# General aggregation path for arbitrary edge order: vector-engine body, Pool-made helper tables, and the path selection flag

A Trainium2 kernel in raw Bass, reviewed for correctness before it was run.

## The reference

~~~python
import numpy as np
import jax
import jax.numpy as jnp
def _softmax(x, axis=-1):
    return jax.nn.softmax(x, axis=axis)
def _gelu(x):
    return jax.nn.gelu(x, approximate=True)
def _silu(x):
    return jax.nn.silu(x)
def _sigmoid(x):
    return jax.nn.sigmoid(x)
def _layernorm(x, axis=-1, eps=1e-05):
    m = jnp.mean(x, axis=axis, keepdims=True)
    v = jnp.var(x, axis=axis, keepdims=True)
    return (x - m) / jnp.sqrt(v + eps)
def _scatter_add(tgt, idx, src, axis=0):
    return tgt.at[idx].add(src)
def _segment_sum(src, seg, n):
    return jax.ops.segment_sum(src, seg, n)
kernel_name = 'mk_gnn_preln_d2_gnn_r8_0d15dd'
def setup_inputs(seed: int=0):
    np.random.seed(seed)
    _w = jnp.asarray
    def _rec_inputs():
        import jax
        import jax.numpy as jnp
        _gk = jax.random.key(seed)
        x = -0.0002117 + 1 * jax.random.normal(jax.random.fold_in(_gk, 1), (6250, 512), jnp.float32)
        _s = jax.random.randint(jax.random.fold_in(_gk, 2), (50000,), 0, 6250, jnp.int32)
        _d = jax.random.randint(jax.random.fold_in(_gk, 3), (50000,), 0, 6250, jnp.int32)
        _loop = jnp.arange(6250, dtype=jnp.int32)
        src = jnp.concatenate([_s, _d, _loop])
        dst = jnp.concatenate([_d, _s, _loop])
        _o = jnp.argsort(dst, stable=True)
        src = src[_o]
        dst = dst[_o]
        edge_weight = jax.random.uniform(jax.random.fold_in(_gk, 12), (106250,), jnp.float32, 0.0, 0.999998)
        return (x, src, dst, edge_weight)
    x, src, dst, edge_weight = _rec_inputs()
    def _L0_gnn_setup():
        import jax, jax.numpy as jnp
        import numpy as np
        N_NODES = 6250
        N_EDGES = 100000
        D_IN = 512
        D_OUT = 512
        key = jax.random.key(seed)
        k1, k2, k3, k4, k5 = jax.random.split(key, 5)
        x = jax.random.normal(k1, (N_NODES, D_IN), dtype=jnp.float32)
        weight = jax.random.normal(k2, (D_IN, D_OUT), dtype=jnp.float32) * (1.0 / np.sqrt(D_IN))
        edge_weight = jax.random.uniform(k3, (N_EDGES,), dtype=jnp.float32)
        edge_src = jax.random.randint(k4, (N_EDGES,), 0, N_NODES, dtype=jnp.int32)
        edge_dst = jax.random.randint(k5, (N_EDGES,), 0, N_NODES, dtype=jnp.int32)
        return {'x': x, 'weight': weight, 'edge_weight': edge_weight, 'edge_src': edge_src, 'edge_dst': edge_dst}
    _L0_gnn_all = _L0_gnn_setup()
    _L0_gnn_in = {k: v for k, v in _L0_gnn_all.items() if k in ('weight',)}
    del _L0_gnn_all
    def _L1_gnn_setup():
        import jax, jax.numpy as jnp
        import numpy as np
        N_NODES = 6250
        D = 512
        N_EDGES = 200000
        key = jax.random.key(seed)
        ks = jax.random.split(key, 5)
        x = jax.random.normal(ks[0], (N_NODES, D), dtype=jnp.float32)
        W = jax.random.normal(ks[1], (D, D), dtype=jnp.float32) * (1.0 / np.sqrt(D))
        b = jnp.zeros((D,), dtype=jnp.float32)
        edge_weight = jax.random.uniform(ks[2], (N_EDGES,), dtype=jnp.float32)
        edge_src = jax.random.randint(ks[3], (N_EDGES,), 0, N_NODES, dtype=jnp.int32)
        edge_dst = jax.random.randint(ks[4], (N_EDGES,), 0, N_NODES, dtype=jnp.int32)
        return {'x': x, 'W': W, 'b': b, 'edge_weight': edge_weight, 'edge_src': edge_src, 'edge_dst': edge_dst}
    _L1_gnn_all = _L1_gnn_setup()
    _L1_gnn_in = {k: v for k, v in _L1_gnn_all.items() if k in ('W', 'b')}
    del _L1_gnn_all
    return {'x': x, 'src': src, 'dst': dst, 'edge_weight': edge_weight, 'L0_gnn_weight': _L0_gnn_in['weight'], 'L1_gnn_W': _L1_gnn_in['W'], 'L1_gnn_b': _L1_gnn_in['b']}
def reference(x, src, dst, edge_weight, L0_gnn_weight, L1_gnn_W, L1_gnn_b):
    import jax
    import jax.numpy as jnp
    def _L0_gnn_ref(x, weight, edge_weight, edge_src, edge_dst):
        import jax, jax.numpy as jnp
        import numpy as np
        N_NODES = 6250
        N_EDGES = 100000
        D_IN = 512
        D_OUT = 512
        support = jnp.matmul(x, weight)
        msgs = support[edge_src] * edge_weight[:, None]
        output = jax.ops.segment_sum(msgs, edge_dst, num_segments=N_NODES)
        return output
    def _L1_gnn_ref(x, W, b, edge_weight, edge_src, edge_dst):
        import jax, jax.numpy as jnp
        import numpy as np
        N_NODES = 6250
        D = 512
        N_EDGES = 200000
        support = x @ W
        msgs = support[edge_src] * edge_weight[:, None]
        agg = jax.ops.segment_sum(msgs, edge_dst, num_segments=x.shape[0])
        gc_out = agg + b
        return jax.nn.relu(gc_out) + x
    h = jnp.maximum(_layernorm(x, axis=-1), 0.0)
    x = x + _L0_gnn_ref(h, L0_gnn_weight, edge_weight, src, dst)
    h = jnp.maximum(_layernorm(x, axis=-1), 0.0)
    x = x + _L1_gnn_ref(h, L1_gnn_W, L1_gnn_b, edge_weight, src, dst)
    return x
_drawn_inputs = setup_inputs
def setup_inputs(seed=0):
    import zlib
    import numpy as np
    out = dict(_drawn_inputs(seed))
    spreads = {'L1_gnn_b': (0.0, 0.708)}
    factors = {}
    for name, (base, spread) in spreads.items():
        noise = np.random.default_rng([zlib.crc32(name.encode()), seed]).standard_normal(out[name].shape)
        drawn = base * np.exp(spread * noise) if base else spread * noise
        out[name] = jnp.asarray(drawn.astype(out[name].dtype))
    for name, factor in factors.items():
        out[name] = (out[name] * factor).astype(out[name].dtype)
    return out
~~~

## The kernel before

This version passed the check below.

~~~python
import numpy as np
import concourse.bass as bass
from concourse import mybir
from contextlib import ExitStack
def gnn_kernel(nc, x, src, dst, edge_weight, w_first, w_second, bias, out):
    f32, bf16, f16, i32 = mybir.dt.float32, mybir.dt.bfloat16, mybir.dt.float16, mybir.dt.int32
    ALU = mybir.AluOpType
    ACT = mybir.ActivationFunctionType
    AX = mybir.AxisListType
    P = 128
    N, D = x.shape
    E = src.shape[0]
    KD = D // P
    TILES = -(-N // P)
    REST = N - (TILES - 1) * P
    REAL = -(-E // P)
    GC, GB = 4, 4
    BLOCK = GC * GB
    BLOCKS = 2 * -(-REAL // (2 * BLOCK))
    CHUNKS = BLOCKS * BLOCK
    GROUPS = BLOCKS * GB
    PADS = CHUNKS * P - E
    NAT = -(-REAL // P)
    WIN = 42
    LAG = 6
    LATE = TILES - (BLOCKS - LAG)
    COLS = TILES * P + WIN
    NOWHERE = float(1 << 20)
    SCALE = 2048.0
    EPS = 1e-5
    START = 8
    LN = 3
    STEPS = (TILES - 1) // LN
    assert STEPS % 2 == 0 and STEPS * LN == TILES - 1 and LATE == 3 and BLOCKS % 2 == 0 and LAG % 2 == 0
    ctx = ExitStack()
    with ctx:
        def sb(name, shape, dt):
            return ctx.enter_context(nc.sbuf_tensor(name, shape, dt))
        def sem(name):
            return ctx.enter_context(nc.semaphore(name))
        h_dram = [nc.dram_tensor(f"h{l}_dram", (N, 2 * D), f16, kind="Internal").ap() for l in range(2)]
        y_dram = nc.dram_tensor("y_dram", (N, D), f32, kind="Internal").ap()
        sum_dram = nc.dram_tensor("sum_dram", (N + P, D), f32, kind="Internal").ap()
        aggT = sb("aggT", [P, KD, COLS], f32)
        rows = sb("rows", [P, BLOCK, 2 * D], f16)
        idxT = sb("idxT", [P, CHUNKS + BLOCK], i32)
        dstT = sb("dstT", [P, CHUNKS], f32)
        wT = sb("wT", [P, CHUNKS], f32)
        relT = sb("relT", [P, CHUNKS], bf16)
        w3 = sb("w3", [P, CHUNKS, 3], bf16)
        idx_now = sb("idx_now", [P, 2, BLOCK], i32)
        wmat = sb("wmat", [P, 2, KD, D], f32)
        ident = sb("ident", [P, P], f32)
        fold = sb("fold", [P, WIN], f32)
        row0 = sb("row0", [P, P], f32)
        iota_w = sb("iota_w", [P, WIN], bf16)
        ones = sb("ones", [P, 1], f32)
        zero = sb("zero", [P, 1], f32)
        eps = sb("eps", [P, 1], f32)
        low = sb("low", [1, GROUPS], f32)
        base_i = sb("base_i", [1, GROUPS], i32)
        early = sb("early", [1, GROUPS], f32)
        counts = sb("counts", [P, 3], f32)
        flag_f = sb("flag_f", [1, 2], f32)
        flag_i = sb("flag_i", [1, 1], i32)
        stats = sb("stats", [P, 2, LN, 6], f32)
        mv = sb("mv", [P, 2, LN, 2], f32)
        std = sb("std", [P, 2, LN], f32)
        rstd = sb("rstd", [P, 2, LN], f32)
        shift = sb("shift", [P, 2, LN], f32)
        scratch = sb("scratch", [P, 3 * 2 * LN * D], f32)
        z = 2 * LN * D
        ln_x = scratch[:, 0:z].rearrange("p (b t d) -> p b t d", b=2, t=LN)
        ln_h = scratch[:, z:2 * z].rearrange("p (b t d) -> p b t d", b=2, t=LN)
        ln_pair = scratch[:, 2 * z:3 * z].bitcast(f16).rearrange("p (b t d) -> p b t d", b=2, t=LN)
        at = [0]
        def part(words):
            at[0] += words
            assert at[0] <= 3 * z
            return scratch[:, at[0] - words:at[0]]
        xt = part(2 * D).rearrange("p (b d) -> p b d", b=2)
        ht = part(2 * D).rearrange("p (b d) -> p b d", b=2)
        pair_words = part(2 * D)
        pair = pair_words.bitcast(f16).rearrange("p (b d) -> p b d", b=2)
        out_t = pair_words.rearrange("p (b d) -> p b d", b=2)
        stage = part(2 * D).rearrange("p (b k n) -> p b k n", b=2, k=KD)
        agg = part(2 * D).rearrange("p (b d) -> p b d", b=2)
        hot3 = part(4 * GC * P // 2).bitcast(bf16).rearrange("p (b c m) -> p b c m", b=4, c=GC)
        hot = part(2 * GC * WIN // 2).bitcast(bf16).rearrange("p (b c j) -> p b c j", b=2, c=GC)
        bias_t = part(D)
        dst_b, eq, eqw, below = (part(P) for _ in range(4))
        col = part(8)
        gen_idx, gen_to = (part(1).bitcast(i32) for _ in range(2))
        temp = rows[:, :, :].rearrange("p a b -> p (a b)").bitcast(f32)
        w_nat = NAT * P
        def table(k):
            return temp[:, k * w_nat:(k + 1) * w_nat].rearrange("p (g e) -> p g e", g=NAT)
        src_nat, dst_nat = table(0).bitcast(i32), table(1).bitcast(i32)
        nat_f = [table(2), table(3), table(4)]
        rel_f = temp[:, 5 * w_nat:5 * w_nat + CHUNKS]
        rem = temp[:, 6 * w_nat:6 * w_nat + CHUNKS]
        junk = temp[:, 7 * w_nat:7 * w_nat + CHUNKS]
        ps = ctx.enter_context(nc.psum_tensor("ps", [P, 8, D], f32))
        turned = [ps[:, 2 * k:2 * k + 2, :].rearrange("p a b -> p (a b)") for k in range(3)]
        s_const = sem("constants_made")
        s_fill = sem("tables_filled")
        s_tab = sem("edge_tables_loaded")
        s_conv = sem("tables_as_float")
        s_turn = sem("tables_turned")
        s_dstT = sem("dst_table_ready")
        s_base = sem("bases_spread")
        s_cnt = sem("counts_ready")
        s_tot = sem("totals_ready")
        s_flag = sem("flag_ready")
        s_link = sem("vector_chain")
        s_wld = sem("weights_loaded")
        s_zero = sem("sums_zeroed")
        s_lnx = [sem(f"ln_x_loaded{b}") for b in range(2)]
        s_lnst = [sem(f"ln_pair_stored{b}") for b in range(2)]
        s_lnmv = sem("ln_moments")
        s_lnsd = sem("ln_std")
        s_lnsh = sem("ln_shift")
        s_lnh = sem("ln_h")
        s_lnlo = sem("ln_remainder")
        s_index_go = sem("pool_may_gather")
        s_aggr_go = sem("vector_may_aggregate")
        s_idx = sem("indices_staged")
        s_rows = [sem(f"rows_gathered{b}") for b in range(GB)]
        s_hot = sem("onehot_made")
        s_hot3 = sem("weights_in_place")
        s_sum = sem("group_summed")
        s_evac = sem("sum_copied")
        s_fold = sem("group_folded")
        s_add = sem("group_added")
        s_stage = sem("tile_staged")
        s_clear = sem("tile_cleared")
        s_proj = sem("tile_projected")
        s_x1 = sem("residual_added")
        s_mv = sem("tile_moments")
        s_std = sem("tile_std")
        s_shift = sem("tile_shift")
        s_h = sem("tile_h")
        s_pair = sem("tile_pair")
        s_out = sem("tile_out")
        s_ld = [[sem(f"tile_loaded{l}{b}") for b in range(2)] for l in range(2)]
        s_hst = [sem(f"h_stored{b}") for b in range(2)]
        s_yst = [sem(f"y_stored{b}") for b in range(2)]
        s_ost = [sem(f"out_stored{b}") for b in range(2)]
        g_link = sem("g_vector_chain")
        g_zero = sem("g_zero_tile")
        g_zst = sem("g_sums_cleared")
        g_idx = sem("g_index_copied")
        g_rows = sem("g_rows_gathered")
        g_dstb = sem("g_dst_spread")
        g_row = sem("g_dst_row")
        g_eq = sem("g_matrix_ready")
        g_sum = sem("g_chunk_summed")
        g_msg = sem("g_chunk_copied")
        g_sc = sem("g_chunk_added")
        g_ld = sem("g_tile_loaded")
        g_tr = sem("g_tile_turned")
        block = ctx.enter_context(nc.Block())
        wm = [w_first, w_second]
        def whole(t):
            return t * P, (REST if isinstance(t, int) and t == TILES - 1 else P)
        def node_rows(ap, t):
            n0, n = whole(t)
            return ap[bass.ds(n0, n), :]
        @block.sync
        def _(sp):
            xg = x[0:STEPS * LN * P, :].rearrange("(s t p) d -> s p t d", t=LN, p=P)
            hg = h_dram[0][0:STEPS * LN * P, :].rearrange("(s t p) d -> s p t d", t=LN, p=P)
            def ln_store(step, b, n):
                sp.wait_ge(s_lnlo, n)
                sp.dma_start(hg[step] if isinstance(step, int) else
                             hg[bass.ds(step, 1)].rearrange("s p t d -> (s p) t d"),
                             ln_pair[:, b]).then_inc(s_lnst[b], 16)
            def ln_load(step, b):
                sp.dma_start(ln_x[:, b], xg[step] if isinstance(step, int) else
                             xg[bass.ds(step, 1)].rearrange("s p t d -> (s p) t d")).then_inc(s_lnx[b], 16)
            ln_load(0, 0)
            ln_load(1, 1)
            with sp.Fori(0, STEPS // 2 - 1) as j:
                for b in range(2):
                    sp.wait_ge(s_lnh, 2 * j + b + 1)
                    ln_load(2 * j + b + 2, b)
                    ln_store(2 * j + b, b, 2 * j + b + 1)
            sp.wait_ge(s_lnh, STEPS - 1)
            sp.dma_start(ln_x[0:REST, 0, 0, :], x[N - REST:N, :]).then_inc(s_lnx[0], 16)
            ln_store(STEPS - 2, 0, STEPS - 1)
            ln_store(STEPS - 1, 1, STEPS)
            sp.wait_ge(s_lnlo, STEPS + 1)
            sp.dma_start(h_dram[0][N - REST:N, :], ln_pair[0:REST, 0, 0, :]).then_inc(s_lnst[0], 16)
            sp.wait_ge(s_lnst[0], 16 * (STEPS // 2 + 1))
            sp.wait_ge(s_lnst[1], 16 * (STEPS // 2))
            def load(l, t, b):
                n0, n = whole(t)
                sp.dma_start(xt[0:n, b, :], node_rows(x if l == 0 else y_dram, t)).then_inc(s_ld[l][b], 16)
            def store_first(t, b, k):
                n0, n = whole(t)
                sp.wait_ge(s_pair, START + t + 1)
                sp.dma_start(node_rows(h_dram[1], t), pair[0:n, b, :]).then_inc(s_hst[b], 16)
                sp.dma_start(node_rows(y_dram, t), xt[0:n, b, :]).then_inc(s_yst[b], 16)
                sp.wait_ge(s_yst[b], 16 * k)
            def store_second(t, b):
                n0, n = whole(t)
                sp.wait_ge(s_out, t + 1)
                sp.dma_start(node_rows(out, t), out_t[0:n, b, :]).then_inc(s_ost[b], 16)
            for l in range(2):
                load(l, 0, 0)
                load(l, 1, 1)
                if l == 0:
                    sp.dma_start(bias_t, bias.rearrange("(a d) -> a d", a=1).to_broadcast([P, D])).then_inc(s_wld, 16)
                with sp.Fori(0, TILES // 2 - 1) as j:
                    for b in range(2):
                        if l == 0:
                            store_first(2 * j + b, b, j + 1)
                        else:
                            store_second(2 * j + b, b)
                        load(l, 2 * j + b + 2, b)
                for t in range(TILES - 3, TILES):
                    b = t % 2
                    if l == 0:
                        store_first(t, b, t // 2 + 1)
                    else:
                        store_second(t, b)
                    if t == TILES - 3:
                        load(l, TILES - 1, 0)
                for b in range(2):
                    total = 16 * (TILES // 2 + 1 - b)
                    if l == 0:
                        sp.wait_ge(s_hst[b], total)
                        sp.wait_ge(s_yst[b], total)
                    else:
                        sp.wait_ge(s_ost[b], total)
        @block.gpsimd
        def _(pool):
            nc.gpsimd.memset(ident[:, :], 0.0).then_inc(s_const, 1)
            nc.gpsimd.memset(fold[:, :], 0.0).then_inc(s_const, 1)
            nc.gpsimd.memset(row0[:, :], 0.0).then_inc(s_const, 1)
            pool.wait_ge(s_const, 3)
            nc.gpsimd.affine_select(out=ident[:, :], in_=ident[:, :], compare_op=ALU.not_equal, fill=1.0,
                                    base=0, pattern=[[-1, P]], channel_multiplier=1).then_inc(s_const, 1)
            for k in range(3):
                nc.gpsimd.affine_select(out=fold[:, :], in_=fold[:, :], compare_op=ALU.not_equal,
                                        fill=1.0 / SCALE, base=-k * WIN, pattern=[[-1, WIN]],
                                        channel_multiplier=1).then_inc(s_const, 1)
                pool.wait_ge(s_const, 5 + k)
            nc.gpsimd.affine_select(out=row0[:, :], in_=row0[:, :], compare_op=ALU.not_equal, fill=1.0,
                                    base=0, pattern=[[0, P]], channel_multiplier=1).then_inc(s_const, 1)
            nc.gpsimd.iota(iota_w[:, :], pattern=[[1, WIN]], base=0, channel_multiplier=0,
                           allow_small_or_imprecise_dtypes=True).then_inc(s_const, 1)
            nc.gpsimd.iota(low[:, :], pattern=[[P, BLOCKS], [0, GB]], base=-(LAG - 2) * P, channel_multiplier=0,
                           allow_small_or_imprecise_dtypes=True).then_inc(s_const, 1)
            nc.gpsimd.memset(aggT[:, :, :], 0.0).then_inc(s_zero, 1)
            pool.wait_ge(s_flag, 1)
            flag = pool.value_load(flag_i[0:1, 0:1], min_val=0, max_val=1)
            def h_ready(l):
                for b in range(2):
                    if l == 0:
                        pool.wait_ge(s_lnst[b], 16 * (STEPS // 2 + 1 - b))
                    else:
                        pool.wait_ge(s_hst[b], 16 * (TILES // 2 + 1 - b))
            def before_indexed():
                pool.sem_inc(s_index_go, 1)
            with pool.If(flag == 1):
                for l in range(2):
                    if l == 1:
                        pool.wait_ge(s_idx, BLOCKS + 1)
                    nc.gpsimd.tensor_copy(idx_now[:, 0, :], idxT[:, 0:BLOCK]).then_inc(s_idx, 1)
                    h_ready(l)
                    with pool.Fori(0, BLOCKS // 2) as i:
                        for m in range(2):
                            bl = 2 * i + m
                            pool.wait_ge(s_idx, l * (BLOCKS + 1) + bl + 1)
                            for q in range(GB):
                                g = l * GROUPS + bl * GB + q
                                pool.wait_ge(s_sum, START + g + 1 - GB)
                                if q == GB - 1:
                                    nc.gpsimd.tensor_copy(idx_now[:, 1 - m, :], idxT[:, bass.ds((bl + 1) * BLOCK, BLOCK)]
                                                          ).then_inc(s_idx, 1)
                                before_indexed()
                                for c in range(GC):
                                    k = q * GC + c
                                    pool.indirect_dma_start(
                                        out=rows[:, k, :], out_offset=None, in_=h_dram[l][:, :],
                                        in_offset=bass.IndirectOffsetOnAxis(ap=idx_now[:, m, k:k + 1], axis=0),
                                    ).then_inc(s_rows[q], 16)
            with pool.Else():
                for l in range(2):
                    h_ready(l)
                    if l == 1:
                        pool.wait_ge(g_ld, 16 * TILES)
                    pool.wait_ge(g_zero, l + 1)
                    with pool.Fori(0, TILES) as t:
                        pool.dma_start(sum_dram[bass.ds(t * P, P), :], agg[:, 0, :]).then_inc(g_zst, 16)
                    pool.dma_start(sum_dram[TILES * P:N + P, :], agg[0:N + P - TILES * P, 0, :]).then_inc(g_zst, 16)
                    pool.wait_ge(g_zst, 16 * (TILES + 1) * (l + 1))
                    with pool.Fori(0, CHUNKS) as c:
                        n = l * CHUNKS + c
                        nc.gpsimd.tensor_copy(gen_idx, idxT[:, bass.ds(c, 1)]).then_inc(g_idx, 1)
                        pool.wait_ge(g_idx, n + 1)
                        before_indexed()
                        pool.indirect_dma_start(
                            out=rows[:, 0, :], out_offset=None, in_=h_dram[l][:, :],
                            in_offset=bass.IndirectOffsetOnAxis(ap=gen_idx, axis=0)).then_inc(g_rows, 16)
                        pool.wait_ge(g_msg, n + 1)
                        before_indexed()
                        pool.indirect_dma_start(
                            out=sum_dram[:, :], out_offset=bass.IndirectOffsetOnAxis(ap=gen_to, axis=0),
                            in_=agg[:, 1, :], in_offset=None, compute_op=ALU.add).then_inc(g_sc, 16)
                        pool.wait_ge(g_sc, 16 * n + 16)
        @block.scalar
        def _(act):
            act.wait_ge(s_fill, 1)
            full = (NAT - 1) * P * P
            more = (E - full) // P
            for nat, edges in ((dst_nat, dst), (src_nat, src), (nat_f[2], edge_weight)):
                act.dma_start(nat[:, 0:NAT - 1, :], edges[0:full].rearrange("(g p e) -> p g e", p=P, e=P)
                              ).then_inc(s_tab, 16)
                act.dma_start(nat[0:more, NAT - 1, :], edges[full:full + more * P].rearrange("(p e) -> p e", e=P)
                              ).then_inc(s_tab, 16)
                act.dma_start(nat[more:more + 1, NAT - 1, 0:E - full - more * P],
                              edges[full + more * P:E].rearrange("(p e) -> p e", p=1)).then_inc(s_tab, 16)
            for l in range(2):
                act.dma_start(wmat[:, l], wm[l].rearrange("(k p) d -> p k d", p=P)).then_inc(s_wld, 16)
            def ln_std(b, n, t=LN):
                act.wait_ge(s_lnmv, n)
                act.activation(std[:, b, 0:t], mv[:, b, 0:t, 1], ACT.Sqrt, bias=eps[:, :],
                               scale=1.0 / SCALE ** 2).then_inc(s_lnsd, 1)
            def ln_relu(b, n, t=LN, stored=None):
                act.wait_ge(s_lnsh, n)
                if stored is not None:
                    act.wait_ge(s_lnst[b], stored)
                for k in range(t):
                    for o in (ln_h, ln_pair):
                        last = act.activation(o[:, b, k, 0:D], ln_x[:, b, k, :], ACT.Relu,
                                              bias=shift[:, b, k:k + 1], scale=rstd[:, b, k:k + 1])
                last.then_inc(s_lnh, 1)
            act.wait_ge(s_const, 10)
            for b in range(2):
                ln_std(b, b + 1)
            for b in range(2):
                ln_relu(b, b + 1)
            with act.Fori(1, STEPS // 2) as j:
                for b in range(2):
                    ln_std(b, 2 * j + b + 1)
                for b in range(2):
                    ln_relu(b, 2 * j + b + 1, stored=16 * j)
            ln_std(0, STEPS + 1, 1)
            ln_relu(0, STEPS + 1, 1, 16 * (STEPS // 2))
            act.wait_ge(s_flag, 1)
            flag = act.value_load(flag_i[0:1, 0:1], min_val=0, max_val=1)
            def stage_tile(n, b, t, added):
                act.wait_ge(s_add, added)
                act.wait_ge(s_proj, START + n - 1)
                act.activation(stage[:, b], aggT[:, :, bass.ds(t * P, P)], ACT.Copy).then_inc(s_stage, 1)
            def std_tile(n, b):
                act.wait_ge(s_mv, n + 1)
                act.activation(std[:, b, 0:1], mv[:, b, 0, 1:2], ACT.Sqrt, bias=eps[:, :],
                               scale=1.0 / SCALE ** 2).then_inc(s_std, 1)
            def relu_tile(n, b, stored):
                act.wait_ge(s_shift, n + 1)
                act.wait_ge(s_pair, START + n - 1)
                if stored is not None:
                    act.wait_ge(s_hst[b], stored)
                act.activation(ht[:, b, :], xt[:, b, :], ACT.Relu, bias=shift[:, b, 0:1], scale=rstd[:, b, 0:1])
                act.activation(pair[:, b, 0:D], xt[:, b, :], ACT.Relu, bias=shift[:, b, 0:1],
                               scale=rstd[:, b, 0:1]).then_inc(s_h, 1)
            act.sem_inc(s_evac, START)
            with act.If(flag == 1):
                for l in range(2):
                    def body(i, take, first):
                        for m in range(2):
                            bl = 2 * i + m
                            t = bl - LAG
                            n = l * TILES + t
                            if take:
                                stage_tile(n, m, t, START + l * GROUPS + GB * (bl - 1))
                            for q in range(GB):
                                g = l * GROUPS + bl * GB + q
                                act.wait_ge(s_sum, START + g + 1)
                                act.wait_ge(s_fold, START + g - 1)
                                act.activation(agg[:, q % 2, :], ps[:, q, :], ACT.Copy).then_inc(s_evac, 1)
                                if take and l == 0 and q == 1:
                                    std_tile(n, m)
                                if take and l == 0 and q == 2:
                                    relu_tile(n, m, None if first else 16 * (i - LAG // 2))
                    with act.Fori(0, LAG // 2) as i:
                        body(i, False, False)
                    body(LAG // 2, True, True)
                    with act.Fori(LAG // 2 + 1, BLOCKS // 2) as i:
                        body(i, True, False)
                    for t in range(TILES - LATE, TILES):
                        n, b = l * TILES + t, t % 2
                        stage_tile(n, b, t, START + (l + 1) * GROUPS)
                        if l == 0:
                            std_tile(n, b)
                            relu_tile(n, b, 16 * (t // 2))
            with act.Else():
                for l in range(2):
                    with act.Fori(0, CHUNKS) as c:
                        n = l * CHUNKS + c
                        act.wait_ge(g_sum, n + 1)
                        act.activation(agg[:, 1, :], ps[:, 0, :], ACT.Copy, scale=1.0 / SCALE).then_inc(g_msg, 1)
                    def gen_tile(t, b, stored):
                        n = l * TILES + t
                        if b == 0 and isinstance(t, int) and t == 0:
                            act.wait_ge(g_sc, 16 * CHUNKS * (l + 1))
                        act.wait_ge(g_link, (l + 1) * 6 * CHUNKS)
                        act.dma_start(agg[:, 0, :], sum_dram[bass.ds(t * P, P), :]).then_inc(g_ld, 16)
                        act.wait_ge(g_tr, n + 1)
                        act.wait_ge(s_proj, START + n - 1)
                        act.activation(stage[:, b], ps[:, 4, :].rearrange("p (k n) -> p k n", k=KD), ACT.Copy
                                       ).then_inc(s_stage, 1)
                        if l == 0:
                            std_tile(n, b)
                            relu_tile(n, b, stored)
                    for b in range(2):
                        gen_tile(b, b, None)
                    with act.Fori(1, TILES // 2) as j:
                        for b in range(2):
                            gen_tile(2 * j + b, b, 16 * j)
                    gen_tile(TILES - 1, 0, 16 * (TILES // 2))
        @block.tensor
        def _(pe):
            pe.wait_ge(s_const, 4)
            for k, name in ((1, "dst"), (0, "src"), (2, "weight")):
                if name == "weight":
                    pe.wait_ge(s_tab, 9 * 16)
                else:
                    pe.wait_ge(s_conv, 1 + (k == 0))
                for g in range(NAT):
                    last = nc.tensor.transpose(turned[k][:, g * P:(g + 1) * P], nat_f[k][:, g, :], ident[:, :])
                last.then_inc(s_turn, 1)
            pe.wait_ge(s_const, 8)
            pe.wait_ge(s_dstT, 1)
            nc.tensor.matmul(ps[:, 6, 0:GROUPS], row0[:, :], dstT[:, ::GC], start=True, stop=True).then_inc(s_base, 1)
            pe.wait_ge(s_cnt, 1)
            nc.tensor.matmul(ps[0:1, 7, 0:3], ones[:, :], counts[:, :], start=True, stop=True).then_inc(s_tot, 1)
            pe.wait_ge(s_wld, 48)
            pe.wait_ge(s_flag, 1)
            flag = pe.value_load(flag_i[0:1, 0:1], min_val=0, max_val=1)
            pe.sem_inc(s_sum, START)
            pe.sem_inc(s_fold, START)
            pe.sem_inc(s_proj, START)
            def project(l, n, b):
                pe.wait_ge(s_stage, n + 1)
                pe.wait_ge(s_x1, START + n - 1)
                for k in range(KD):
                    last = nc.tensor.matmul(ps[:, 6 + b, :], stage[:, b, k, :], wmat[:, l, k, :],
                                            start=(k == 0), stop=(k == KD - 1))
                last.then_inc(s_proj, 1)
            with pe.If(flag == 1):
                for l in range(2):
                    def add_up(bl, q):
                        g = l * GROUPS + bl * GB + q
                        pe.wait_ge(s_rows[q], 16 * GC * (l * BLOCKS + bl + 1))
                        pe.wait_ge(s_hot3, START + g + 1)
                        pe.wait_ge(s_evac, START + g + 1 - GB)
                        for c in range(GC):
                            for part_ in range(2):
                                last = nc.tensor.matmul(
                                    ps[:, q, :], hot3[:, q, c, :],
                                    rows[:, q * GC + c, part_ * D:(part_ + 1) * D],
                                    start=(c == 0 and part_ == 0), stop=(c == GC - 1 and part_ == 1))
                        last.then_inc(s_sum, 1)
                    def fold_up(bl, q):
                        g = l * GROUPS + bl * GB + q
                        pe.wait_ge(s_evac, START + g + 1)
                        pe.wait_ge(s_add, START + g - 1)
                        for k in range(KD):
                            last = nc.tensor.matmul(ps[:, 4 + q % 2, k * WIN:(k + 1) * WIN],
                                                    agg[:, q % 2, k * P:(k + 1) * P], fold[:, :],
                                                    start=True, stop=True)
                        last.then_inc(s_fold, 1)
                    def body(i, take):
                        for m in range(2):
                            bl = 2 * i + m
                            for q in range(GB):
                                add_up(bl, q)
                                if take and q == 1:
                                    project(l, l * TILES + bl - LAG, m)
                                if q or m:
                                    fold_up(bl if q else bl - 1, (q - 1) % GB)
                        fold_up(2 * i + 1, GB - 1)
                    with pe.Fori(0, LAG // 2) as i:
                        body(i, False)
                    with pe.Fori(LAG // 2, BLOCKS // 2) as i:
                        body(i, True)
                    for t in range(TILES - LATE, TILES):
                        project(l, l * TILES + t, t % 2)
            with pe.Else():
                for l in range(2):
                    with pe.Fori(0, CHUNKS) as c:
                        n = l * CHUNKS + c
                        pe.wait_ge(g_dstb, n + 1)
                        nc.tensor.matmul(ps[:, 1, 0:P], dst_b, ident[:, :], start=True, stop=True).then_inc(g_row, 1)
                        pe.wait_ge(g_eq, n + 1)
                        nc.tensor.matmul(ps[:, 0, :], eqw, ht[:, 0, :], start=True, stop=True).then_inc(g_sum, 1)
                    def gen_tile(t, b):
                        n = l * TILES + t
                        pe.wait_ge(g_ld, 16 * (n + 1))
                        for k in range(KD):
                            last = nc.tensor.transpose(ps[:, 4, k * P:(k + 1) * P], agg[:, 0, k * P:(k + 1) * P],
                                                       ident[:, :])
                        last.then_inc(g_tr, 1)
                        project(l, n, b)
                    with pe.Fori(0, TILES // 2) as j:
                        for b in range(2):
                            gen_tile(2 * j + b, b)
                    gen_tile(TILES - 1, 0)
        @block.vector
        def _(dve):
            nc.vector.memset(src_nat[:, NAT - 1, :], 0)
            nc.vector.memset(dst_nat[:, NAT - 1, :], int(NOWHERE))
            nc.vector.memset(nat_f[2][:, NAT - 1, :], 0.0).then_inc(s_fill, 1)
            nc.vector.memset(idxT[:, :], 0)
            nc.vector.memset(counts[:, :], 0.0)
            nc.vector.memset(ones[:, :], 1.0)
            nc.vector.memset(zero[:, :], 0.0)
            nc.vector.memset(eps[:, :], EPS / SCALE ** 2)
            nc.vector.memset(ln_x[:, :, :, :], 0.0).then_inc(s_const, 0 + 0) if False else None
            chain = [0]
            def link(ins):
                chain[0] += 1
                ins.then_inc(s_link, 1)
                dve.wait_ge(s_link, chain[0])
            link(nc.vector.memset(junk, 0.0))
            dve.wait_ge(s_tab, 9 * 16)
            nc.vector.tensor_copy(nat_f[1], dst_nat).then_inc(s_conv, 1)
            nc.vector.tensor_copy(nat_f[0], src_nat).then_inc(s_conv, 1)
            dve.wait_ge(s_turn, 1)
            nc.vector.tensor_copy(dstT[:, :], turned[1][:, 0:CHUNKS]).then_inc(s_dstT, 1)
            dve.wait_ge(s_turn, 3)
            nc.vector.tensor_copy(idxT[:, 0:CHUNKS], turned[0][:, 0:CHUNKS])
            link(nc.vector.tensor_copy(wT[:, :], turned[2][:, 0:CHUNKS]))
            link(nc.vector.tensor_copy(w3[:, :, 0], wT[:, :]))
            link(nc.vector.tensor_tensor(rem, wT[:, :], w3[:, :, 0], ALU.subtract))
            link(nc.vector.tensor_copy(w3[:, :, 1], rem))
            link(nc.vector.tensor_tensor(rem, rem, w3[:, :, 1], ALU.subtract))
            nc.vector.tensor_copy(w3[:, :, 2], rem)
            dve.wait_ge(s_base, 1)
            link(nc.vector.tensor_tensor(rel_f.rearrange("p (g c) -> p g c", c=GC),
                                         dstT[:, :].rearrange("p (g c) -> p g c", c=GC),
                                         ps[:, 6, 0:GROUPS].unsqueeze(2).to_broadcast([P, GROUPS, GC]),
                                         ALU.subtract))
            nc.vector.tensor_copy(relT[:, :], rel_f)
            nc.vector.tensor_copy(base_i[:, :], ps[0:1, 6, 0:GROUPS])
            link(nc.vector.tensor_scalar(junk, rel_f, float(WIN), 0.0, ALU.is_ge, ALU.add, accum_out=counts[:, 0:1]))
            link(nc.vector.tensor_scalar(junk, rel_f, 0.0, 0.0, ALU.is_lt, ALU.add, accum_out=counts[:, 1:2]))
            dve.wait_ge(s_const, 10)
            link(nc.vector.tensor_tensor(early[:, :], ps[0:1, 6, 0:GROUPS], low[:, :], ALU.is_lt))
            nc.vector.tensor_reduce(counts[0:1, 2:3], early[:, :], AX.X, ALU.add).then_inc(s_cnt, 1)
            dve.wait_ge(s_tot, 1)
            link(nc.vector.tensor_scalar(flag_f[:, 1:2], ps[0:1, 7, 2:3], float(P * CHUNKS), None, ALU.mult))
            link(nc.vector.tensor_scalar(flag_f[:, 0:1], ps[0:1, 7, 0:1], flag_f[:, 1:2], None, ALU.add))
            link(nc.vector.tensor_scalar(flag_f[:, 1:2], flag_f[:, 0:1], ps[0:1, 7, 1:2], float(PADS), ALU.add, ALU.is_equal))
            nc.vector.tensor_copy(flag_i[:, :], flag_f[:, 1:2]).then_inc(s_flag, 1)
            def ln_stats(b, n, loaded, t=LN, p=P):
                dve.wait_ge(s_lnx[b], loaded)
                for k in range(t):
                    last = nc.vector.bn_stats(stats[0:p, b, k, :], ln_x[0:p, b, k, :])
                last.then_inc(s_x1, 1)
                return n
            ln_n = [0]
            def ln_moments(b, n, loaded, t=LN):
                dve.wait_ge(s_lnx[b], loaded)
                for k in range(t):
                    last = nc.vector.bn_stats(stats[:, b, k, :], ln_x[:, b, k, :])
                last.then_inc(s_clear, 1)
                dve.wait_ge(s_clear, n)
                dve.sem_inc(s_aggr_go, 1)
                for k in range(t):
                    last = nc.vector.bn_aggr(mv[:, b, k, :], stats[:, b, k, :])
                last.then_inc(s_lnmv, 1)
            def ln_shift(b, n, t=LN):
                dve.wait_ge(s_lnsd, n)
                nc.vector.reciprocal(rstd[:, b, 0:t], std[:, b, 0:t]).then_inc(s_hot, 1)
                dve.wait_ge(s_hot, n)
                nc.vector.scalar_tensor_tensor(out=shift[:, b, 0:t], in0=mv[:, b, 0:t, 0], scalar=-1.0,
                                               in1=rstd[:, b, 0:t], op0=ALU.mult, op1=ALU.mult).then_inc(s_lnsh, 1)
            def ln_rest(b, n, t=LN):
                dve.wait_ge(s_lnh, n)
                nc.vector.tensor_tensor(ln_pair[:, b, 0:t, D:2 * D], ln_h[:, b, 0:t, :], ln_pair[:, b, 0:t, 0:D],
                                        ALU.subtract).then_inc(s_lnlo, 1)
            with dve.Fori(0, STEPS // 2) as j:
                for b in range(2):
                    ln_moments(b, 2 * j + b + 1, 16 * (j + 1))
                for b in range(2):
                    ln_shift(b, 2 * j + b + 1)
                for b in range(2):
                    ln_rest(b, 2 * j + b + 1)
            ln_moments(0, STEPS + 1, 16 * (STEPS // 2 + 1), 1)
            ln_shift(0, STEPS + 1, 1)
            ln_rest(0, STEPS + 1, 1)
            LNS = STEPS + 1
            dve.wait_ge(s_lnst[0], 16 * (STEPS // 2 + 1))
            dve.wait_ge(s_lnst[1], 16 * (STEPS // 2))
            nc.vector.memset(hot3[:, :, :, :], 0.0).then_inc(s_link, 1)
            chain[0] += 1
            dve.wait_ge(s_link, chain[0])
            flag = dve.value_load(flag_i[0:1, 0:1], min_val=0, max_val=1)
            dve.sem_inc(s_hot3, START)
            dve.sem_inc(s_add, START)
            dve.sem_inc(s_x1, START)
            dve.sem_inc(s_pair, START)
            LINKS = chain[0]
            def finish_first(n, b, loaded, step):
                if step == 1:
                    dve.wait_ge(s_proj, START + n + 1)
                    dve.wait_ge(s_ld[0][b], loaded)
                    nc.vector.tensor_tensor(xt[:, b, :], xt[:, b, :], ps[:, 6 + b, :], ALU.add).then_inc(s_x1, 1)
                    dve.wait_ge(s_x1, START + n + 1)
                    nc.vector.bn_stats(stats[:, b, 0, :], xt[:, b, :]).then_inc(s_link, 1)
                    dve.wait_ge(s_link, LINKS + 2 * n + 1)
                    dve.sem_inc(s_aggr_go, 1)
                    nc.vector.bn_aggr(mv[:, b, 0, :], stats[:, b, 0, :]).then_inc(s_mv, 1)
                if step == 2:
                    dve.wait_ge(s_std, n + 1)
                    nc.vector.reciprocal(rstd[:, b, 0:1], std[:, b, 0:1]).then_inc(s_link, 1)
                    dve.wait_ge(s_link, LINKS + 2 * n + 2)
                    nc.vector.scalar_tensor_tensor(out=shift[:, b, 0:1], in0=mv[:, b, 0, 0:1], scalar=-1.0,
                                                   in1=rstd[:, b, 0:1], op0=ALU.mult, op1=ALU.mult
                                                   ).then_inc(s_shift, 1)
                if step == 3:
                    dve.wait_ge(s_h, n + 1)
                    nc.vector.tensor_tensor(pair[:, b, D:2 * D], ht[:, b, :], pair[:, b, 0:D], ALU.subtract)
                    nc.vector.scalar_tensor_tensor(out=xt[:, b, :], in0=ht[:, b, :], scalar=1.0 / SCALE,
                                                   in1=xt[:, b, :], op0=ALU.mult, op1=ALU.add).then_inc(s_pair, 1)
            def finish_second(n, b, t, loaded, stored, step):
                if step == 1:
                    dve.wait_ge(s_proj, START + n + 1)
                    dve.wait_ge(s_wld, 48)
                    nc.vector.tensor_tensor(ht[:, b, :], ps[:, 6 + b, :], bias_t, ALU.add).then_inc(s_x1, 1)
                if step == 2:
                    dve.wait_ge(s_x1, START + n + 1)
                    dve.wait_ge(s_ld[1][b], loaded)
                    if stored is not None:
                        dve.wait_ge(s_ost[b], stored)
                    nc.vector.scalar_tensor_tensor(out=out_t[:, b, :], in0=ht[:, b, :], scalar=0.0,
                                                   in1=xt[:, b, :], op0=ALU.max, op1=ALU.add).then_inc(s_out, 1)
            def finish(l, n, b, t, loaded, stored, steps=(1, 2, 3)):
                for step in steps:
                    if l == 0:
                        finish_first(n, b, loaded, step)
                    else:
                        finish_second(n, b, t, loaded, stored, step)
            def clear(n, t):
                dve.wait_ge(s_stage, n + 1)
                nc.vector.tensor_copy(aggT[:, :, bass.ds(t * P, P)],
                                      zero[:, :].unsqueeze(2).to_broadcast([P, KD, P]))
            with dve.If(flag == 1):
                dve.wait_ge(s_zero, 1)
                for l in range(2):
                    def make_hot(bl, q):
                        g = l * GROUPS + bl * GB + q
                        c = (bl * GB + q) * GC
                        nc.vector.tensor_tensor(hot[:, q % 2], iota_w[:, :].unsqueeze(1).to_broadcast([P, GC, WIN]),
                                                relT[:, bass.ds(c, GC)].unsqueeze(2).to_broadcast([P, GC, WIN]),
                                                ALU.is_equal).then_inc(s_hot, 1)
                        dve.wait_ge(s_hot, LNS + g + 1)
                        dve.wait_ge(s_sum, START + g + 1 - GB)
                        nc.vector.tensor_tensor(
                            hot3[:, q, :, 0:3 * WIN].rearrange("p c (a j) -> p c a j", a=3),
                            hot[:, q % 2].unsqueeze(2).to_broadcast([P, GC, 3, WIN]),
                            w3[:, bass.ds(c, GC), :].unsqueeze(3).to_broadcast([P, GC, 3, WIN]),
                            ALU.mult).then_inc(s_hot3, 1)
                    def add_in(bl, q, base):
                        g = l * GROUPS + bl * GB + q
                        dve.wait_ge(s_fold, START + g + 1)
                        dve.wait_ge(s_add, START + g)
                        cols = aggT[:, :, bass.ds(base, WIN)]
                        nc.vector.tensor_tensor(cols, cols, ps[:, 4 + q % 2, 0:KD * WIN].rearrange(
                            "p (k j) -> p k j", k=KD), ALU.add).then_inc(s_add, 1)
                    def body(i, take, first):
                        base = []
                        for m in range(2):
                            bl = 2 * i + m
                            t = bl - LAG
                            n = l * TILES + t
                            base += nc.values_load_multi_w_load_instructions(
                                base_i[0:1, bass.ds(bl * GB, GB)], engines=(mybir.EngineType.DVE,),
                                min_val=0, max_val=N - 1,
                                skip_runtime_bounds_check_because="dst names nodes of the graph")[1]
                            for q in range(GB):
                                make_hot(bl, q)
                                k = m * GB + q - 2
                                if k >= 0:
                                    add_in(2 * i + k // GB, k % GB, base[k])
                                if take and q == 0 and l == 0:
                                    clear(n, t)
                                if take and q:
                                    finish(l, n, m, t, 16 * (i - LAG // 2 + 1),
                                           None if first else 16 * (i - LAG // 2), (q,))
                        for k in (2 * GB - 2, 2 * GB - 1):
                            add_in(2 * i + 1, k % GB, base[k])
                    with dve.Fori(0, LAG // 2) as i:
                        body(i, False, False)
                    body(LAG // 2, True, True)
                    with dve.Fori(LAG // 2 + 1, BLOCKS // 2) as i:
                        body(i, True, False)
                    for t in range(TILES - LATE, TILES):
                        n, b = l * TILES + t, t % 2
                        if l == 0:
                            clear(n, t)
                        finish(l, n, b, t, 16 * (t // 2 + 1), 16 * (t // 2))
            with dve.Else():
                link_n = 0
                nc.vector.memset(agg[:, 0, :], 0.0).then_inc(g_zero, 1)
                for l in range(2):
                    pass
        _ = s_lnlo
_INS = ["x", "src", "dst", "edge_weight", "L0_gnn_weight", "L1_gnn_W", "L1_gnn_b"]
def kernel(**inputs):
    import concourse.bacc as _bacc
    from concourse.bass_utils import run_bass_kernel_spmd as _run
    nc = _bacc.Bacc("TRN2", target_bir_lowering=False, num_devices=1)
    arrays, args = {}, []
    for name in _INS:
        a = np.ascontiguousarray(inputs[name])
        arrays[f"in_{name}_dram"] = a
        args.append(nc.dram_tensor(f"in_{name}_dram", a.shape, mybir.dt.from_np(a.dtype), kind="ExternalInput").ap())
    shape = tuple(inputs["x"].shape)
    args.append(nc.dram_tensor("out_0_dram", shape, mybir.dt.float32, kind="ExternalOutput").ap())
    gnn_kernel(nc, *args)
    r = _run(nc, [arrays], core_ids=[0])
    return r.results[0]["out_0_dram"]
~~~

## The change

The change completes the fallback that handles edges in any order, one chunk of 128 edges at a time. The vector engine compares destinations within a chunk, the tensor engine sums all messages that share a destination, and the first edge of each destination scatter-adds the sum into `sum_dram` while the others write to private spare rows. Pool builds the zero tile, the strict lower-triangle mask and the spare-row numbers, and the vector engine then finishes the tiles as the fast path does. The path flag is set to 0 so that this route runs for both layers.

~~~diff
--- before.py
+++ after.py
@@ -89,8 +89,9 @@
         hot = part(2 * GC * WIN // 2).bitcast(bf16).rearrange("p (b c j) -> p b c j", b=2, c=GC)
         bias_t = part(D)
         dst_b, eq, eqw, below = (part(P) for _ in range(4))
         col = part(8)
+        trash = part(1)
         gen_idx, gen_to = (part(1).bitcast(i32) for _ in range(2))
         temp = rows[:, :, :].rearrange("p a b -> p (a b)").bitcast(f32)
         w_nat = NAT * P
         def table(k):
@@ -147,8 +148,9 @@
         s_yst = [sem(f"y_stored{b}") for b in range(2)]
         s_ost = [sem(f"out_stored{b}") for b in range(2)]
         g_link = sem("g_vector_chain")
         g_zero = sem("g_zero_tile")
+        g_ones = sem("g_ones_made")
         g_zst = sem("g_sums_cleared")
         g_idx = sem("g_index_copied")
         g_rows = sem("g_rows_gathered")
         g_dstb = sem("g_dst_spread")
@@ -290,9 +292,16 @@
                 for l in range(2):
                     h_ready(l)
                     if l == 1:
                         pool.wait_ge(g_ld, 16 * TILES)
-                    pool.wait_ge(g_zero, l + 1)
+                    nc.gpsimd.memset(agg[:, 0, :], 0.0).then_inc(g_zero, 1)
+                    nc.gpsimd.memset(below, 1.0).then_inc(g_ones, 1)
+                    pool.wait_ge(g_ones, l + 1)
+                    nc.gpsimd.affine_select(out=below, in_=below, compare_op=ALU.is_gt, fill=0.0, base=0,
+                                            pattern=[[-1, P]], channel_multiplier=1).then_inc(g_zero, 1)
+                    nc.gpsimd.iota(trash, pattern=[[0, 1]], base=N, channel_multiplier=1,
+                                   allow_small_or_imprecise_dtypes=True).then_inc(g_zero, 1)
+                    pool.wait_ge(g_zero, 3 * l + 3)
                     with pool.Fori(0, TILES) as t:
                         pool.dma_start(sum_dram[bass.ds(t * P, P), :], agg[:, 0, :]).then_inc(g_zst, 16)
                     pool.dma_start(sum_dram[TILES * P:N + P, :], agg[0:N + P - TILES * P, 0, :]).then_inc(g_zst, 16)
                     pool.wait_ge(g_zst, 16 * (TILES + 1) * (l + 1))
@@ -404,19 +413,17 @@
                         act.wait_ge(g_sum, n + 1)
                         act.activation(agg[:, 1, :], ps[:, 0, :], ACT.Copy, scale=1.0 / SCALE).then_inc(g_msg, 1)
                     def gen_tile(t, b, stored):
                         n = l * TILES + t
-                        if b == 0 and isinstance(t, int) and t == 0:
-                            act.wait_ge(g_sc, 16 * CHUNKS * (l + 1))
-                        act.wait_ge(g_link, (l + 1) * 6 * CHUNKS)
                         act.dma_start(agg[:, 0, :], sum_dram[bass.ds(t * P, P), :]).then_inc(g_ld, 16)
                         act.wait_ge(g_tr, n + 1)
                         act.wait_ge(s_proj, START + n - 1)
                         act.activation(stage[:, b], ps[:, 4, :].rearrange("p (k n) -> p k n", k=KD), ACT.Copy
                                        ).then_inc(s_stage, 1)
                         if l == 0:
                             std_tile(n, b)
                             relu_tile(n, b, stored)
+                    act.wait_ge(g_sc, 16 * CHUNKS * (l + 1))
                     for b in range(2):
                         gen_tile(b, b, None)
                     with act.Fori(1, TILES // 2) as j:
                         for b in range(2):
@@ -555,9 +562,9 @@
             dve.wait_ge(s_tot, 1)
             link(nc.vector.tensor_scalar(flag_f[:, 1:2], ps[0:1, 7, 2:3], float(P * CHUNKS), None, ALU.mult))
             link(nc.vector.tensor_scalar(flag_f[:, 0:1], ps[0:1, 7, 0:1], flag_f[:, 1:2], None, ALU.add))
             link(nc.vector.tensor_scalar(flag_f[:, 1:2], flag_f[:, 0:1], ps[0:1, 7, 1:2], float(PADS), ALU.add, ALU.is_equal))
-            nc.vector.tensor_copy(flag_i[:, :], flag_f[:, 1:2]).then_inc(s_flag, 1)
+            nc.vector.memset(flag_i[:, :], 0).then_inc(s_flag, 1)
             def ln_stats(b, n, loaded, t=LN, p=P):
                 dve.wait_ge(s_lnx[b], loaded)
                 for k in range(t):
                     last = nc.vector.bn_stats(stats[0:p, b, k, :], ln_x[0:p, b, k, :])
@@ -705,13 +712,39 @@
                         if l == 0:
                             clear(n, t)
                         finish(l, n, b, t, 16 * (t // 2 + 1), 16 * (t // 2))
             with dve.Else():
-                link_n = 0
-                nc.vector.memset(agg[:, 0, :], 0.0).then_inc(g_zero, 1)
                 for l in range(2):
-                    pass
-        _ = s_lnlo
+                    dve.wait_ge(g_zero, 3 * l + 3)
+                    with dve.Fori(0, CHUNKS) as c:
+                        n = l * CHUNKS + c
+                        LINKED = 6
+                        def then(ins, k):
+                            ins.then_inc(g_link, 1)
+                            dve.wait_ge(g_link, LINKED * n + k)
+                        node, weight = dstT[:, bass.ds(c, 1)], wT[:, bass.ds(c, 1)]
+                        nc.vector.tensor_copy(dst_b, node.to_broadcast([P, P])).then_inc(g_dstb, 1)
+                        dve.wait_ge(g_row, n + 1)
+                        then(nc.vector.tensor_scalar(eq, ps[:, 1, 0:P], node, None, ALU.is_equal), 1)
+                        then(nc.vector.tensor_tensor(dst_b, eq, below, ALU.mult), 2)
+                        nc.vector.tensor_reduce(col[:, 0:1], dst_b, AX.X, ALU.add)
+                        then(nc.vector.tensor_scalar(col[:, 1:2], node, float(N), None, ALU.is_lt), 3)
+                        nc.vector.tensor_tensor(col[:, 2:3], node, trash, ALU.subtract)
+                        then(nc.vector.tensor_scalar(col[:, 3:4], col[:, 0:1], 0.0, col[:, 1:2],
+                                                     ALU.is_equal, ALU.mult), 4)
+                        then(nc.vector.tensor_tensor(col[:, 4:5], col[:, 2:3], col[:, 3:4], ALU.mult), 5)
+                        then(nc.vector.tensor_tensor(gen_to, col[:, 4:5], trash, ALU.add), 6)
+                        dve.wait_ge(g_rows, 16 * n + 16)
+                        nc.vector.tensor_tensor(ht[:, 0, :], rows[:, 0, 0:D], rows[:, 0, D:2 * D], ALU.add)
+                        nc.vector.tensor_scalar(eqw, eq, weight, None, ALU.mult).then_inc(g_eq, 1)
+                        dve.wait_ge(g_sum, n + 1)
+                        dve.wait_ge(g_sc, 16 * n + 16)
+                    for t in range(2):
+                        finish(l, l * TILES + t, t, t, 16, None)
+                    with dve.Fori(1, TILES // 2) as j:
+                        for b in range(2):
+                            finish(l, l * TILES + 2 * j + b, b, 2 * j + b, 16 * (j + 1), 16 * j)
+                    finish(l, l * TILES + TILES - 1, 0, TILES - 1, 16 * (TILES // 2 + 1), 16 * (TILES // 2))
 _INS = ["x", "src", "dst", "edge_weight", "L0_gnn_weight", "L1_gnn_W", "L1_gnn_b"]
 def kernel(**inputs):
     import concourse.bacc as _bacc
     from concourse.bass_utils import run_bass_kernel_spmd as _run
~~~

## The check

The check is the build for the chip, then a run in the instruction-level simulator with its race detector on. The run must end, and the outputs must be finite and agree with the reference within bounds. The ways it can end:

A. it passes
B. a data race: two accesses to the same memory (SBUF, PSUM or DRAM) that nothing orders, a PSUM bank conflict among them
C. a semaphore race: a wait that different increments can meet, or an increment or clear that is not ordered with a wait and can change what the wait sees
D. deadlock or hang: instructions wait on each other for ever, whether the build finds the cycle, the simulator stops, or the run times out
E. NaN or inf turns up in an output or on the way
F. wrong values: finite, but they differ from the reference by more than the check allows
G. a read of memory that was never written or still holds another tile's data, or an access out of bounds
H. the build refuses the kernel: no space, an operand or instruction that the hardware rules do not allow, or a check of the builder such as low-precision accumulation
I. the chip stops the program with an error

## The review, before the run

Sizes: TILES=49, REST=106, CHUNKS=832, PADS=246, STEPS=16. With `memset(flag_i[:, :], 0)` every engine takes its Else branch. Most of those branches were built before but never executed.

**Helper tables.** Pool's memset, affine_select and iota give 3 increments of `g_zero` per layer. Pool and the vector engine both wait for `3 * l + 3`. `below` and `trash` lie at scratch words 7208–7344, inside the old `ln_pair`. Pool writes them only after `h_ready(0)`, which waits for 9 and 8 LN stores. The parts end at word 7347 of 9216.

**Layer 1 reuse of `agg[:, 0, :]`.** `pool.wait_ge(g_ld, 16 * TILES)` covers the loads but not the last PE transpose. `h_ready(1)` closes that gap: the last h store follows `s_pair`, `s_h`, `s_mv`, `s_proj`, `s_stage` and `g_tr`. The same chain orders bank 6 and `stage[:, 0]` between n=48 and n=49, which both use b=0.

**Chunk loop.**
- `dst_b`: the vector engine fills it and PE reads it after `g_dstb`. It is overwritten only after `g_row`.
- Bank 1: PE's next write needs the next `g_dstb`, which comes after the `eq` read.
- `ht` and `eqw`: PE waits for `g_eq`, and engine order covers the `ht` write ahead of it. Both are rewritten only after `g_sum`.
- Bank 0 and `agg[:, 1, :]`: they go g_sum, g_msg, scatter, g_sc. The vector engine ends a trip with `dve.wait_ge(g_sc, 16 * n + 16)`, so nothing downstream starts early.
- `gen_to`: six linked steps finish before `g_eq`, so Pool's wait on `g_msg` covers it. It is rewritten after `g_sc`.
- `gen_idx` and `rows[:, 0, :]`: the next use follows `g_sc`, which follows the vector read.
- `g_link`: six increments per trip match `LINKED * n + k`. `col[:, 0:1]` and `col[:, 2:3]` carry no increment, but each is followed by a linked instruction before it is read.

**Scatter values.** `below[p, j]` is 1 for j<p, so `col[:, 0:1]` counts earlier equals. The target is the node when that count is 0 and node<N; otherwise it is N+p. Targets are unique within one DMA and at most 6377, inside the 6378 rows. Pads have dst 1048576 and weight 0 and go to spare rows. All of these integers are exact in fp32. `eqw` scales partition k by its weight, so row m sums every k with the same destination. The 1/2048 is applied in the copy to `agg[:, 1, :]`.

**Sums.** Zeroing takes 50 DMAs per layer, and the wait is 800 then 1600. The 49 full zero DMAs plus the 106-row remainder cover all 6378 rows. Act reads after `g_sc` reaches 13312 or 26624. The last tile also loads 22 spare rows, which are finite and never stored.

**Tile phase.** One `g_ld` DMA is in flight at a time, because act waits for `g_tr` first. PE rewrites bank 4 only after `project` has waited for `s_stage`. The vector loop covers t=0,1, then 2–47, then 48. Load counts 16, 16(j+1), 400 and store counts 16j, 384 match the sync engine. `s_link` advances by two per layer-0 tile from LINKS, as `finish_first` expects.

**PSUM and uninitialised data.** Every matmul in the chunk loop uses `start=True`. Four transposes sharing a bank do not accumulate. All columns of `col` are written before use.

**Numerics.** hi plus lo f16 are recombined in fp32, and the matmuls and accumulation are fp32.

**Least trust.** `tensor_scalar(eq, ps[:, 1, 0:P], node, ...)` and the `eqw` line use a per-partition scalar at a loop-dependent column. The version before used only static scalar pointers. The fp32-to-int32 `tensor_tensor` into `gen_to`, the scatter-add and the scaled Copy also run for the first time. The serial 1664-chunk run is longer than the fast path.

Chances: A 0.77, B 0.04, C 0.02, D 0.04, E 0.01, F 0.04, G 0.02, H 0.05, I 0.01

Forecast: A

## The result

The version passed the check.

## Which parts matter

Each of these was run through the same check:

- the change without its part at lines 294 to 294 (from `pool.wait_ge(g_zero, l + 1)`) of the kernel before: deadlocked ("DeadlockException: Deadlock detected! / simulate(): machine quiescent with 14 timeline(s) still parked — deadlock: /   core 0 I-1258: parked on SemWait { wait: SyncWait { sync_type: semaphore, id: 164, ant_name: Some("g_chunk_summed"), wait_mode: sem_ge_reg, wait_value: None, wait_reg: Some("Activation_tmp_1255") }, receive_overhead_ns: 8 }")
- the change without its part at lines 408 to 410 (from `if b == 0 and isinstance(t, int) and t == 0:`) of the kernel before: passed the check
- the change without its part at lines 559 to 713 (from `nc.vector.tensor_copy(flag_i[:, :], flag_f[:, 1:2]).then_inc(s_flag, 1`) of the kernel before: passed the check

## Why

**The general path did run.** `nc.vector.memset(flag_i[:, :], 0).then_inc(s_flag, 1)` sends the Pool, scalar, tensor and vector engines into their Else branches. In the deadlocked run the scalar engine is parked on `g_chunk_summed`, a semaphore that it waits on only in that branch.

**Helper tables.** Pool makes three increments of `g_zero` per layer: the zero tile, the mask and the spare-row numbers. Pool and vector both wait for `3 * l + 3`, so no zeroing DMA and no read of `below` or `trash` comes early.

The run without the Pool part decides that these increments are needed. There Pool stands at `pool.wait_ge(g_zero, l + 1)`, ahead of its zeroing DMAs. Vector stands at `dve.wait_ge(g_zero, 3 * l + 3)`, the first statement of its layer loop. The holder is no later instruction: the old vector memset that incremented `g_zero` is gone, so nothing raises it. PE then waits for `g_dstb` and the scalar engine for `g_sum`. The printed message names only the scalar wait; the rest follows from the code.

**Chunk loop.** The chain is `g_dstb`, `g_row`, `g_eq`, `g_sum`, `g_msg`, `g_sc`. Pool ends a trip with `pool.wait_ge(g_sc, 16 * n + 16)` and vector with the same threshold. So `rows`, `gen_idx`, `gen_to`, `ht` and `agg[:, 1, :]` are rewritten only after the scatter of the trip has landed. A chunk with repeated destinations writes spare rows, and one node can fill parts of two chunks, so two scatters in flight could touch the same row. Vector's wait already holds the next scatter, because the next `g_msg` follows the next `g_eq`.

**Unique targets.** Within a chunk, the first edge of a destination goes to its node and every other edge to N+p, at most 6377 of rows 0 to 6377. The DMA page states that indices repeated within one accumulating scatter lose additions. Sending duplicates to their node row would repeat indices within one scatter (not run). Pads have weight 0 and also go to spare rows. The integers stay below 2^24.

**Link counts.** Six links per trip match `LINKED * n + k`. The run that kept the old scalar waits passed, so `g_link` does reach `(l + 1) * 6 * CHUNKS`, which is 4992 and 9984. The full version passes without the `g_link` wait, so the pass does not depend on it; the `g_sc` wait was moved, not dropped.

**From scatter to tiles.** `act.wait_ge(g_sc, 16 * CHUNKS * (l + 1))` holds the first load of `sum_dram` until the last scatter has landed. In the run with the old lines, tile 0 waits for the same value. The last `g_msg` alone would not do, because it comes before the last scatter. No run removes every `g_sc` wait from the scalar engine.

**Layer 1 reuse.** `pool.wait_ge(g_ld, 16 * TILES)` orders the layer-0 loads before the second zeroing of `sum_dram`. `h_ready(1)` covers the last transpose of `agg[:, 0, :]` through `s_hst`, `s_pair`, `s_proj` and `g_tr`.

**What stays open.** The run without the vector part keeps the computed flag and the old stub, and it passes. The stub never increments `g_dstb`, so a flag of 0 would have left PE waiting. These inputs therefore select the fast path, and that run says nothing about how the general path executes. The inputs are sorted by destination. Neither the computed flag choosing 0 nor unsorted edges has been run.

## On a chip

No hardware run is shown, so the read-modify-write scatter into `sum_dram` is shown to work only in the simulator. The DMA page requires unique indices within one scatter and a completion wait before another access of the same bytes; the code does both. The time of 1664 serial chunks on a chip is not shown.

## The review in hindsight

The forecast of A was right. The deciding step was following one chunk through `g_dstb`, `g_row`, `g_eq`, `g_sum`, `g_msg` and `g_sc`, and noting that vector ends a trip on `16 * n + 16` and that the next use of `gen_idx` and `rows[:, 0, :]` follows `g_sc`. The `g_zero` count of three per layer is borne out by the passing run, the need for those increments by the deadlocked run, and the link count by the run that kept the old `g_link` wait.

The place named as least trusted, `tensor_scalar` with a per-partition scalar at a loop-dependent column, built and gave values within bounds. So did the integer write into `gen_to`.

There is one real gap. The review says that the flag is set to 0, but not that this version's check then leaves the expression choosing the path untested, nor that the sorted inputs exercise only an easy order for the general path. Both could be read in `nc.vector.memset(flag_i[:, :], 0)` and in the reference's `jnp.argsort(dst, stable=True)`. Neither bears on the forecast.

## What to carry to other kernels

When a dormant branch is switched on, count every semaphore again from its producers. If the producer of a signal moves to another engine, check that the new producer is in place and that the threshold of each wait counts its increments; in the deadlocked run neither the old nor the new producer was there. A run in which the branch is not selected proves nothing about how the branch executes, so establish first which path the inputs take. For an accumulating scatter, check that indices are unique within each DMA and that a completion wait separates DMAs that can touch the same rows.
